# A change to a kernel

A Trainium2 kernel in Tile for eight cores. Each change is traced through the code before it is run; then its result is given, and at the end why.

## The inputs

From the reference program:

~~~python
kernel_name = 'mk_conv_preact_d2_conv_nchw16_9132c0'
~~~

The reference program's inputs, by name, type and shape, before any split over the cores:

~~~text
x: bfloat16 [4, 16, 256, 256]
L0_conv_conv_w: bfloat16 [400, 16, 3, 3]
L0_conv_conv_b: bfloat16 [400]
L1_conv_base_weight: bfloat16 [16, 16, 9, 9]
L1_conv_spline_weight: bfloat16 [16, 16, 9, 9, 8]
L1_conv_spline_scaler: bfloat16 [16, 16, 9, 9]
L1_conv_bias_weight: bfloat16 [16]
~~~

## The kernel

This version passes the check below.

~~~python
import numpy as np
import concourse.bass as bass
from concourse import mybir
from concourse.kernels.custom_comms.mesh import tile_mesh_allgather_device
BF = mybir.dt.bfloat16
F16 = mybir.dt.float16
F32 = mybir.dt.float32
ALU = mybir.AluOpType
ACT = mybir.ActivationFunctionType
AX = mybir.AxisListType
RING = [0, 1, 2, 3, 5, 6, 7, 8]
U_GROUPS = [
    [(6, 1, 3), (11, 2, 2), (16, 1, 3)],
    [(0, 1, 5), (5, 5, 3)],
    [(20, 1, 5), (9, 5, 3)],
]
PITCH = 260
WROWS = 136
G8 = [list(range(8))]
SCALE = 1.0 / 256.0
PL = 66 * 256
def input_shard_spec():
    return {"x": (("core_a", "core_b"), None, None, None)}
def _tables():
    p = np.arange(128)
    ident = np.eye(128, dtype=np.float32)
    sel = np.zeros((128, 2, 32), np.float32)
    for r in range(2):
        sel[p, r, 16 * r + p % 16] = SCALE
    ca = p // 8
    cj = p % 16
    a1 = (ca[:, None] // 2 == ca[None, :] // 2) / 16.0
    a1j = (ca[:, None] // 2 == cj[None, :] // 2) / 16.0
    a2 = (cj[:, None] // 2 == cj[None, :] // 2) / 16.0
    mats = np.concatenate([a1, a1j, a2], axis=1).astype(np.float32)
    small = np.concatenate([ident, sel.reshape(128, 64)], axis=1)
    tab = np.zeros((8, 128, 40), np.float32)
    hf = p // 64
    f = (p // 16) % 4
    dd = np.array([0, 2, 1, 3])[f]
    z = 1.5 - f
    a = np.abs(np.abs(z) - 2)
    g0 = np.maximum(2 - a, 0) ** 3 - 4 * np.maximum(1 - a, 0) ** 3
    gm0 = g0 * (z >= 0)
    for core in range(8):
        h = core & 1
        t = tab[core]
        for k in range(8):
            t[:, k] = 0.5 if k // 2 == core // 2 else 0.0
        m0 = np.where(hf == 0, float(h == 1), 1.0)
        m1 = np.where(hf == 1, float(h == 0), 1.0)
        t[:, 8], t[:, 9] = m0, m1
        t[:, 10], t[:, 11] = g0 * (1 - m0), g0 * (1 - m1)
        t[:, 12], t[:, 13] = gm0 * (1 - m0), gm0 * (1 - m1)
        t[:, 14] = np.where((hf == 0) & (dd == 0) & (h == 0), 0.0, 1.0)
        t[:, 15] = np.where((hf == 1) & (dd == 3) & (h == 1), 0.0, 1.0)
        t[:, 16] = np.where((p // 16) % 2 == 0, float(h == 1), float(h == 0))
        t[:, 17] = 1.5 - f
        t[:, 18] = (f - 1.5) / 2.5
        t[:, 19], t[:, 20] = g0, gm0
        for s in range(4):
            t[:, 25 + s] = dd == s
    return small, mats, tab
def kernel(tc, ins, outs):
    nc = tc.nc
    x, out = ins["x"], outs[0]
    cw, cb = ins["L0_conv_conv_w"], ins["L0_conv_conv_b"]
    bw, sw = ins["L1_conv_base_weight"], ins["L1_conv_spline_weight"]
    sc, bias = ins["L1_conv_spline_scaler"], ins["L1_conv_bias_weight"]
    small_np, mats_np, tab_np = _tables()
    small_d = nc.inline_tensor(small_np, name="small_tab")
    mats_d = nc.inline_tensor(mats_np, name="mats_tab")
    tab_d = nc.inline_tensor(tab_np, name="core_tab")
    xw = nc.dram_tensor("xw_pad", [16, WROWS, PITCH], BF)
    x1d = nc.dram_tensor("x1_rows", [2, 16, 66, 256], BF)
    wspl_d = nc.dram_tensor("w_spline", [2, 4, 16, 144], F16)
    wbase_d = nc.dram_tensor("w_base", [16, 144], F16)
    mine_d = nc.dram_tensor("mine_rows", [16, 128, 256], BF)
    gath = nc.dram_tensor("gath_rows", [8, 16, 128, 256], BF)
    pid = nc.sync.partition_id()
    h128 = (pid % 2) * 128
    h128a = (nc.scalar.partition_id() % 2) * 128
    ctx = tc.sbuf_pool(name="const", bufs=1)
    const = ctx.__enter__()
    small = const.tile([128, 192], F32, name="small")
    mats = const.tile([128, 384], F32, name="mats")
    tab = const.tile([128, 40], F32, name="tab")
    ident = const.tile([128, 128], BF, name="ident")
    sel = const.tile([128, 2, 32], BF, name="sel")
    bias_p = const.tile([128, 1], F32, name="bias_p")
    bias_b = const.tile([128, 1], BF, name="bias_b")
    w1 = const.tile([128, 384], BF, name="w1")
    w2 = const.tile([128, 128], BF, name="w2")
    xj = const.tile([128, 8, 2, 256], BF, name="xj")
    xc = const.tile([128, 8, 2, 256], BF, name="xc")
    xh = const.tile([32, 256], BF, name="xh")
    xch = const.tile([32, 256], BF, name="xch")
    x1 = const.tile([128, 8, 2, 256], BF, name="x1")
    x1h = const.tile([32, 256], BF, name="x1h")
    st2 = const.tile([128, 8, 6], F32, name="st2")
    wt = const.tile([128, 2, 4, 3, 32], F16, name="wt")
    ws = const.tile([128, 3, 32], F16, name="ws")
    eps1 = const.tile([128, 1], F32, name="eps1")
    warm = const.tile([128, 1], F32, name="warm")
    nc.vector.memset(eps1[:], 1e-5)
    nc.scalar.activation(warm[:], eps1[:], ACT.Sqrt)
    with tc.sbuf_pool(name="init", bufs=1) as ini, tc.psum_pool(name="psi", bufs=1) as psi:
        xa = ini.tile([128, 16, 512], BF, name="xa")
        xs = x[0].rearrange("c (s r) w -> (c s) (r w)", s=8)
        for k in range(4):
            nc.sync.dma_start(xa[:, 4 * k:4 * k + 4, :].rearrange("p a b -> p (a b)"), xs[:, 2048 * k:2048 * (k + 1)])
        xo = ini.tile([128, 16, 256], BF, name="xo")
        own = x[0, :, bass.ds(h128, 128), :]
        nc.sync.dma_start(xo[:], own.rearrange("c (s r) w -> c s r w", s=8))
        hl = ini.tile([32, 4, 256], BF, name="hl")
        nc.sync.dma_start(hl[:], bass.AP(x, 124 * 256, [[1024, 2], [65536, 16], [256, 4], [1, 256]]))
        nc.sync.dma_start(xh[:], bass.AP(x, 127 * 256, [[256, 2], [65536, 16], [1, 256]]))
        nc.sync.dma_start(tab[:], tab_d[bass.ds(pid, 1), :, :].rearrange("a p k -> (a p) k"))
        nc.gpsimd.dma_start(small[:], small_d[:, :])
        nc.gpsimd.dma_start(mats[:], mats_d[:, :])
        nc.gpsimd.tensor_copy(ident[:], small[:, 0:128])
        nc.gpsimd.tensor_copy(sel[:].rearrange("p a b -> p (a b)"), small[:, 128:192])
        wn = ini.tile([128, 3, 144], BF, name="wn")
        wr = ini.tile([128, 144], BF, name="wr")
        bn = ini.tile([128, 3], BF, name="bn")
        br = ini.tile([128, 1], BF, name="br")
        for t in range(3):
            k0 = 0
            for (u0, us, n) in U_GROUPS[t]:
                nc.scalar.dma_start(wn[16 * k0:16 * (k0 + n), t, :], bass.AP(cw, u0 * 144, [[us * 144, n], [3600, 16], [1, 144]]))
                nc.scalar.dma_start(bn[16 * k0:16 * (k0 + n), t:t + 1], bass.AP(cb, u0, [[us, n], [25, 16], [1, 1]]))
                k0 += n
        nc.scalar.dma_start(wr[:], bass.AP(cw, 12 * 144, [[0, 8], [3600, 16], [1, 144]]))
        nc.scalar.dma_start(br[:], bass.AP(cb, 12, [[0, 8], [25, 16], [1, 1]]))
        st = ini.tile([128, 16, 6], F32, name="st")
        for k in range(16):
            nc.vector.bn_stats(st[:, k, :], xa[:, k, :])
        mv = ini.tile([128, 2], F32, name="mv")
        nc.vector.bn_aggr(mv[:], st[:].rearrange("p a b -> p (a b)"))
        me = ini.tile([128, 2], F32, name="me")
        nc.vector.tensor_copy(me[:, 0:1], mv[:, 0:1])
        nc.vector.scalar_tensor_tensor(me[:, 1:2], mv[:, 0:1], mv[:, 0:1], mv[:, 1:2], ALU.mult, ALU.add)
        pm = psi.tile([128, 2, 2], F32, name="pm")
        nc.tensor.matmul(pm[:, 0, :], lhsT=mats[:, 0:128], rhs=me[:], start=True, stop=True)
        nc.tensor.matmul(pm[:, 1, :], lhsT=mats[:, 128:256], rhs=me[:], start=True, stop=True)
        gs = ini.tile([128, 2, 2], F32, name="gs")
        nc.vector.tensor_copy(gs[:], pm[:])
        va = ini.tile([128, 2], F32, name="va")
        nc.vector.tensor_mul(va[:], gs[:, :, 0], gs[:, :, 0])
        nc.vector.tensor_sub(va[:], gs[:, :, 1], va[:])
        sd = ini.tile([128, 2], F32, name="sd")
        nc.scalar.activation(sd[:], va[:], ACT.Sqrt, bias=eps1[:])
        rs = ini.tile([128, 2], F32, name="rs")
        nc.vector.reciprocal(rs[:], sd[:])
        nb = ini.tile([128, 2], F32, name="nb")
        nc.vector.scalar_tensor_tensor(nb[:], gs[:, :, 0], -1.0, rs[:], ALU.mult, ALU.mult)
        xn = ini.tile([128, 16, PITCH], BF, name="xn")
        nc.gpsimd.memset(xn[:, :, 0:2], 0.0)
        nc.gpsimd.memset(xn[:, :, 258:260], 0.0)
        hn = ini.tile([32, 4, PITCH], BF, name="hn")
        nc.gpsimd.memset(hn[:], 0.0)
        nc.vector.tensor_scalar(xn[:, :, 2:258], xo[:], rs[:, 0:1], nb[:, 0:1], ALU.mult, ALU.add)
        nc.sync.dma_start(xw[:, 4:132, :].rearrange("c (s r) w -> c s (r w)", s=8), xn[:].rearrange("p r w -> p (r w)"))
        hs = ini.tile([32, 2], F32, name="hs")
        nc.vector.tensor_mul(hs[:, 0:1], rs[0:32, 1:2], tab[0:32, 16:17])
        nc.vector.tensor_mul(hs[:, 1:2], nb[0:32, 1:2], tab[0:32, 16:17])
        nc.vector.tensor_scalar(hn[:, :, 2:258], hl[:], hs[:, 0:1], hs[:, 1:2], ALU.mult, ALU.add)
        nc.sync.dma_start(bass.AP(xw, 0, [[132 * PITCH, 2], [WROWS * PITCH, 16], [1, 4 * PITCH]]), hn[:].rearrange("p r w -> p (r w)"))
        wd = ini.tile([128, 3, 145], BF, name="wd")
        for t in range(3):
            wv = wn[:, t, :].rearrange("p (c k) -> p k c", k=9)
            rv = wr[:].rearrange("p (c k) -> p k c", k=9)
            dv = wd[:, t, 0:144].rearrange("p (k c) -> p k c", k=9)
            nc.vector.tensor_sub(dv[:, 0:4, :], wv[:, 0:4, :], rv[:, 0:4, :])
            nc.vector.tensor_sub(dv[:, 4:8, :], wv[:, 5:9, :], rv[:, 5:9, :])
            nc.vector.tensor_sub(dv[:, 8:9, :], wv[:, 4:5, :], rv[:, 4:5, :])
            nc.vector.tensor_sub(wd[:, t, 144:145], bn[:, t:t + 1], br[:])
        pw1 = psi.tile([128, 384], F32, name="pw1")
        pw2 = psi.tile([128, 128], F32, name="pw2")
        nc.gpsimd.memset(w2[:], 0.0)
        for t in range(3):
            nc.tensor.matmul(pw1[:, 128 * t:128 * t + 128], lhsT=wd[:, t, 0:128], rhs=ident[:], start=True, stop=True)
        for t in range(3):
            nc.tensor.matmul(pw2[32 * t:32 * t + 17, :], lhsT=wd[:, t, 128:145], rhs=ident[:], start=True, stop=True)
        nc.vector.tensor_copy(w1[:], pw1[:])
        for t in range(3):
            nc.vector.tensor_copy(w2[32 * t:32 * t + 17, :], pw2[32 * t:32 * t + 17, :])
        for j in range(4):
            for r in range(2):
                for q in range(2):
                    src = x[0, :, bass.ds(h128a + (4 * j + 2 * q + r), 113), :]
                    src = bass.AP(src.tensor, src.offset, [[65536, 16], [16 * 256, 8], [1, 256]])
                    nc.scalar.dma_start(xj[32 * j + 16 * r:32 * j + 16 * r + 16, :, q, :], src)
        cs = ini.tile([128, 2], F32, name="cs")
        nc.vector.tensor_scalar(cs[:, 0:1], rs[:, 1:2], SCALE, None, ALU.mult)
        nc.vector.tensor_scalar(cs[:, 1:2], nb[:, 1:2], SCALE, None, ALU.mult)
        nc.vector.tensor_scalar(xch[:], xh[:], cs[0:32, 0:1], cs[0:32, 1:2], ALU.mult, ALU.add)
        nc.vector.tensor_scalar(xc[:].rearrange("p a b c -> p (a b c)"), xj[:].rearrange("p a b c -> p (a b c)"), cs[:, 0:1], cs[:, 1:2], ALU.mult, ALU.add)
        swt = ini.tile([128, 2, 9, 72], BF, name="swt")
        sct = ini.tile([128, 2, 9, 9], BF, name="sct")
        bwt = ini.tile([128, 2, 9, 9], BF, name="bwt")
        for oo in range(2):
            nc.gpsimd.dma_start(swt[:, oo].rearrange("p k n -> p (k n)"), bass.AP(sw, oo * 10368, [[648, 16], [20736, 8], [1, 648]]))
            nc.gpsimd.dma_start(sct[:, oo].rearrange("p k n -> p (k n)"), bass.AP(sc, oo * 1296, [[81, 16], [2592, 8], [1, 81]]))
            nc.gpsimd.dma_start(bwt[:, oo].rearrange("p k n -> p (k n)"), bass.AP(bw, oo * 1296, [[81, 16], [2592, 8], [1, 81]]))
        nc.gpsimd.dma_start(bias_b[:], bass.AP(bias, 0, [[0, 8], [1, 16], [1, 1]]))
        nc.gpsimd.tensor_copy(bias_p[:], bias_b[:])
        prod = ini.tile([128, 18, 9, 8], F32, name="prod")
        nc.gpsimd.tensor_tensor(
            prod[:],
            swt[:].rearrange("p o k (n s) -> p (o k) n s", s=8),
            sct[:].rearrange("p o k n -> p (o k) n").unsqueeze(3).to_broadcast([128, 18, 9, 8]),
            ALU.mult,
        )
        acc = ini.tile([128, 2, 72], F32, name="acc")
        bac = ini.tile([128, 2, 9], F32, name="bac")
        pv = prod[:].rearrange("p (o k) n s -> p o k (n s)", o=2)
        nc.gpsimd.tensor_add(acc[:], pv[:, :, 0, :], pv[:, :, 1, :])
        nc.gpsimd.tensor_add(bac[:], bwt[:, :, 0, :], bwt[:, :, 1, :])
        for k in range(2, 9):
            nc.gpsimd.tensor_add(acc[:], acc[:], pv[:, :, k, :])
            nc.gpsimd.tensor_add(bac[:], bac[:], bwt[:, :, k, :])
        av = acc[:].rearrange("p o (n s) -> p (o n) s", s=8)
        dif = ini.tile([128, 18, 4], F32, name="dif")
        nc.gpsimd.tensor_sub(dif[:], av[:, :, 4:8], av[:, :, 0:4])
        lh = ini.tile([128, 2, 4, 18], F16, name="lh")
        nc.gpsimd.tensor_scalar(lh[:, 0].rearrange("p f m -> p m f"), av[:, :, 0:4], 1.0 / 6.0, None, ALU.mult)
        nc.gpsimd.tensor_scalar(lh[:, 1].rearrange("p f m -> p m f"), dif[:], 1.0 / 6.0, None, ALU.mult)
        bh = ini.tile([128, 18], F16, name="bh")
        nc.gpsimd.tensor_copy(bh[:], bac[:].rearrange("p o n -> p (o n)"))
        nc.gpsimd.dma_start(bass.AP(wspl_d, 0, [[18, 128], [2304, 8], [1, 18]]), lh[:].rearrange("p a f m -> p (a f) m"))
        nc.gpsimd.dma_start(bass.AP(wbase_d, 0, [[18, 128], [1, 18]]), bh[:])
        wv_ = ini.tile([128, 2, 16, 9], F16, name="wv_")
        wb_ = ini.tile([128, 16, 9], F16, name="wb_")
        for hf in range(2):
            nc.gpsimd.dma_start(wv_[64 * hf:64 * hf + 64].rearrange("p a o n -> p a (o n)"), bass.AP(wspl_d, 0, [[144, 64], [9216, 2], [1, 144]]))
        nc.gpsimd.dma_start(wb_[:].rearrange("p o n -> p (o n)"), bass.AP(wbase_d, 0, [[0, 8], [144, 16], [1, 144]]))
        nc.gpsimd.memset(wt[:], 0.0)
        wsf = ini.tile([128, 3, 2, 16], F32, name="wsf")
        mk2 = ini.tile([128, 3, 16], F32, name="mk2")
        for r in range(2):
            for fi in range(2):
                for dy in range(3):
                    nc.gpsimd.tensor_copy(wt[:, fi, r + dy, :, 16 * r:16 * r + 16], wv_[:, fi, :, 3 * dy:3 * dy + 3].rearrange("p o x -> p x o"))
            for dy in range(3):
                d = r + dy
                dst = mk2[:] if dy else wsf[:, :, r, :]
                nc.gpsimd.tensor_scalar(dst, wb_[:, :, 3 * dy:3 * dy + 3].rearrange("p o n -> p n o"), tab[:, 25 + d:26 + d], None, ALU.mult)
                if dy:
                    nc.gpsimd.tensor_add(wsf[:, :, r, :], wsf[:, :, r, :], mk2[:])
        nc.gpsimd.tensor_copy(ws[:].rearrange("p a b -> p (a b)"), wsf[:].rearrange("p a r b -> p (a r b)"))
    tctx = tc.sbuf_pool(name="t23", bufs=1, reuse_waits="tile")
    tp = tctx.__enter__()
    t2 = tp.tile([128, 2, 33, 256], BF, name="t2")
    t3 = tp.tile([128, 32, 256], BF, name="t3")
    def load_t2(hf, par, k0, n):
        q = 64 * hf
        o = (32 * hf + k0) * 256 + (16 * PL if par == 0 else 256)
        nc.sync.dma_start(t2[q:q + 64, par, k0:k0 + n, :].rearrange("p r w -> p (r w)"), bass.AP(x1d, o, [[0, 4], [PL, 16], [1, n * 256]]))
    def load_t3(hf, p0, n):
        for i in range(2):
            q = 64 * hf + 32 * i
            o = (32 * hf + p0) * 256 + (256 if i else 16 * PL)
            nc.sync.dma_start(t3[q:q + 32, p0:p0 + n, :].rearrange("p r w -> p (r w)"), bass.AP(x1d, o, [[256, 2], [PL, 16], [1, n * 256]]))
    with (
        tc.sbuf_pool(name="s1", bufs=2, reuse_waits="tile") as s1,
        tc.sbuf_pool(name="s1c", bufs=1, reuse_waits="tile") as s1c,
        tc.sbuf_pool(name="s1e", bufs=7, reuse_waits="tile") as s1e,
        tc.psum_pool(name="pl", bufs=2, reuse_waits="tile") as pl,
        tc.psum_pool(name="pr", bufs=1, reuse_waits="tile") as pr,
    ):
        xcts = []
        for i in range(2):
            t_ = s1c.tile([128, 16, PITCH], BF, name=f"xct{i}")
            nc.gpsimd.memset(t_[:], 1.0)
            xcts.append(t_)
        plane = WROWS * PITCH
        def offsets(t):
            res = []
            for (u0, us, n) in U_GROUPS[t]:
                dy, dx = u0 // 5 - 2, u0 % 5 - 2
                step = 1 if us == 1 else (2 if us == 2 else PITCH)
                res.append((dy, dx, step, n))
            return res
        def k1_(lg, pt, rows, first):
            for t in range(3):
                nc.tensor.matmul(lg[:, t, :], lhsT=w1[:, 128 * t:128 * t + 128], rhs=pt[:, 0, rows, 0:256], start=first, stop=not first)
        def k2_(lg, xt, rows, first):
            for t in range(3):
                nc.tensor.matmul(lg[:, t, :], lhsT=w2[32 * t:32 * t + 17, :], rhs=xt[32 * t:32 * t + 17, rows, 0:256], start=first, stop=not first)
        def post(lg, pt, rows):
            e = s1e.tile([128, 3, 512], BF, name="e")
            ex = s1e.tile([128, 3, 512], BF, name="ex")
            nc.scalar.activation(e[:], lg[:], ACT.Exp)
            nc.vector.tensor_mul(
                ex[:].rearrange("p t (r w) -> p t r w", w=256),
                e[:].rearrange("p t (r w) -> p t r w", w=256),
                pt[:, :, rows, 0:256],
            )
            return e, ex
        def finish(num, den, np_, n, xcv, xv, dst):
            y = s1.tile([128, 512], F32, name="y")
            nx = s1.tile([128, 512], F32, name="nx")
            nc.vector.tensor_scalar(y[:np_, :n], den, SCALE, None, ALU.add)
            nc.vector.tensor_add(nx[:np_, :n], num, xcv)
            nc.vector.reciprocal(y[:np_, :n], y[:np_, :n])
            nc.gpsimd.tensor_mul(nx[:np_, :n], nx[:np_, :n], y[:np_, :n])
            nc.gpsimd.tensor_add(dst, nx[:np_, :n], xv)
        def load_group(gi):
            pt = s1.tile([128, 3, 16, PITCH], BF, name="pt")
            xt = xcts[gi % 2]
            row0 = 16 * gi + 4
            for t in range(3):
                k0 = 0
                for (dy, dx, step, n) in offsets(t):
                    o = (row0 + dy) * PITCH + dx + 2
                    nc.sync.dma_start(
                        pt[16 * k0:16 * (k0 + n), t, :, :].rearrange("p r w -> p (r w)"),
                        bass.AP(xw, o, [[step, n], [plane, 16], [1, 16 * PITCH]]),
                    )
                    k0 += n
                nc.sync.dma_start(
                    xt[32 * t:32 * t + 16, :, :].rearrange("p r w -> p (r w)"),
                    bass.AP(xw, row0 * PITCH + 2, [[plane, 16], [1, 16 * PITCH]]),
                )
            return pt, xt
        pt = s1.tile([128, 3, 16, PITCH], BF, name="pt")
        xt = xcts[1]
        for t in range(3):
            k0 = 0
            for (dy, dx, step, n) in offsets(t):
                for i, row in enumerate((3, 132)):
                    o = (row + dy) * PITCH + dx + 2
                    nc.sync.dma_start(pt[16 * k0:16 * (k0 + n), t, i, 0:256], bass.AP(xw, o, [[step, n], [plane, 16], [1, 256]]))
                k0 += n
            nc.sync.dma_start(xt[32 * t:32 * t + 16, 0:2, 0:256], bass.AP(xw, 3 * PITCH + 2, [[plane, 16], [129 * PITCH, 2], [1, 256]]))
        groups = {}
        with tc.manual_schedule(engines={mybir.EngineType.PE}):
            rows = slice(0, 2)
            lg = pl.tile([128, 3, 512], F32, name="lg")
            k1_(lg, pt, rows, True)
            k2_(lg, xt, rows, False)
            e, ex = post(lg, pt, rows)
            num = pr.tile([128, 512], F32, name="num")
            den = pr.tile([128, 512], F32, name="den")
            for ps, src in ((den, e), (num, ex)):
                for r in range(2):
                    for t in range(3):
                        nc.tensor.matmul(ps[0:32, 0:256], lhsT=sel[:, r, :], rhs=src[:, t, 256 * r:256 * r + 256], start=(r == 0 and t == 0), stop=(r == 1 and t == 2))
            finish(num[0:32, 0:256], den[0:32, 0:256], 32, 256, xch[:], xh[:], x1h[:])
            nc.sync.dma_start(bass.AP(x1d, 16 * PL, [[PL, 16], [1, 256]]), x1h[0:16, :])
            nc.sync.dma_start(bass.AP(x1d, 65 * 256, [[PL, 16], [1, 256]]), x1h[16:32, :])
            es = {}
            acc_ps = {}
            def sel_units(S, half):
                gi, r = S // 2, S % 2
                if r == 0 and half == 0:
                    acc_ps[gi] = (pr.tile([128, 512], F32, name="den"), pr.tile([128, 512], F32, name="num"))
                ps = acc_ps[gi][half]
                for t in range(3):
                    for j in range(4):
                        nc.tensor.matmul(ps[32 * j:32 * j + 32, :], lhsT=sel[:, r, :], rhs=es[4 * S + j][half][:, t, :], start=(r == 0 and t == 0), stop=(r == 1 and t == 2))
                if r == 1 and half == 1:
                    den, num = acc_ps.pop(gi)
                    fl = lambda v: v[:, gi, :, :].rearrange("p m w -> p (m w)")
                    finish(num[:], den[:], 128, 512, fl(xc), fl(xj), fl(x1))
                    nc.vector.bn_stats(st2[:, gi, :], fl(x1))
                    nc.sync.dma_start(
                        bass.AP(x1d, (8 * gi + 1) * 256, [[512, 4], [PL, 32], [1, 512]]),
                        x1[:, gi, :, :].rearrange("p m w -> p (m w)"))
                    hf, g = gi // 4, gi % 4
                    if gi == 0:
                        load_t2(0, 0, 0, 1)
                        load_t2(1, 1, 32, 1)
                    load_t2(hf, 0, 8 * g + 1, 8)
                    load_t2(hf, 1, 8 * g, 8)
                    if gi == 3:
                        load_t2(1, 0, 0, 1)
                    if gi == 4:
                        load_t2(0, 1, 32, 1)
                    for (h_, p0, n) in {1: [(0, 0, 15)], 4: [(0, 15, 17), (1, 0, 7)], 6: [(1, 7, 16)], 7: [(1, 23, 9)]}.get(gi, []):
                        load_t3(h_, p0, n)
            for n in range(0, 64, 2):
                S, j = n // 4, n % 4
                gi, r = S // 2, S % 2
                if r == 0 and j == 0:
                    groups[gi] = load_group(gi)
                pt, xt = groups[gi]
                ra = slice(4 * j + r, 4 * j + 4, 2)
                rb = slice(4 * j + 4 + r, 4 * j + 8, 2)
                lga = pl.tile([128, 3, 512], F32, name="lg")
                k1_(lga, pt, ra, True)
                k2_(lga, xt, ra, False)
                es[n] = post(lga, pt, ra)
                lgb = pl.tile([128, 3, 512], F32, name="lg")
                k2_(lgb, xt, rb, True)
                k1_(lgb, pt, rb, False)
                es[n + 1] = post(lgb, pt, rb)
                if S:
                    sel_units(S - 1, j // 2)
            sel_units(15, 0)
            sel_units(15, 1)
    with (
        tc.sbuf_pool(name="s2", bufs=1, reuse_waits="tile") as s2,
        tc.sbuf_pool(name="s2w", bufs=2, reuse_waits="tile") as s2w,
        tc.psum_pool(name="p2", bufs=2) as p2,
        tc.psum_pool(name="p2s", bufs=1) as p2s,
    ):
        mv = s2.tile([128, 2], F32, name="mv2")
        nc.vector.bn_aggr(mv[:], st2[:].rearrange("p a b -> p (a b)"))
        me = s2.tile([128, 2], F32, name="me2")
        nc.vector.tensor_copy(me[:, 0:1], mv[:, 0:1])
        nc.vector.scalar_tensor_tensor(me[:, 1:2], mv[:, 0:1], mv[:, 0:1], mv[:, 1:2], ALU.mult, ALU.add)
        ev = s2.tile([128, 8, 2], F32, name="ev")
        tile_mesh_allgather_device(tc, ev[:], me[:], "R p f -> S p R f", replica_groups=G8)
        em = s2.tile([128, 2, 8], F32, name="em")
        nc.vector.tensor_mul(em[:], ev[:].rearrange("p r k -> p k r"), tab[:, 0:8].unsqueeze(1).to_broadcast([128, 2, 8]))
        ms = s2.tile([128, 2], F32, name="ms")
        nc.vector.tensor_reduce(ms[:], em[:], axis=AX.X, op=ALU.add)
        pm = p2s.tile([128, 2], F32, name="pm2")
        nc.tensor.matmul(pm[:], lhsT=mats[:, 256:384], rhs=ms[:], start=True, stop=True)
        gs = s2.tile([128, 2], F32, name="gs2")
        nc.vector.tensor_copy(gs[:], pm[:])
        va = s2.tile([128, 1], F32, name="va2")
        nc.vector.tensor_mul(va[:], gs[:, 0:1], gs[:, 0:1])
        nc.vector.tensor_sub(va[:], gs[:, 1:2], va[:])
        sd = s2.tile([128, 1], F32, name="sd2")
        nc.scalar.activation(sd[:], va[:], ACT.Sqrt, bias=eps1[:])
        rs = s2.tile([128, 1], F32, name="rs2")
        nc.vector.reciprocal(rs[:], sd[:])
        nb = s2.tile([128, 1], F32, name="nb2")
        nc.vector.scalar_tensor_tensor(nb[:], gs[:, 0:1], -1.0, rs[:], ALU.mult, ALU.mult)
        zs = s2.tile([128, 1], F32, name="zs")
        nc.vector.tensor_scalar(zs[:], rs[:], 2.5, None, ALU.mult)
        zb = s2.tile([128, 1], F32, name="zb")
        nc.vector.tensor_scalar(zb[:], nb[:], 2.5, tab[:, 17:18], ALU.mult, ALU.add)
        th = s2.tile([128, 1], F32, name="th")
        nc.vector.tensor_mul(th[:], sd[:], tab[:, 18:19])
        nc.vector.tensor_add(th[:], th[:], gs[:, 0:1])
        NG = 2 + 66 * 258
        gt = s2.tile([128, NG], F16, name="gt")
        gm = s2.tile([128, NG], F16, name="gm")
        sl = s2.tile([128, 2 + 32 * 258], F16, name="sl")
        gv = gt[:, 2:].rearrange("p (a r w) -> p a r w", a=2, w=258)
        mv_ = gm[:, 2:].rearrange("p (a r w) -> p a r w", a=2, w=258)
        sv = sl[:, 2:].rearrange("p (r w) -> p r w", w=258)
        zero = s2.tile([128, 132], F16, name="zero")
        nc.gpsimd.memset(zero[:], 0.0)
        z66 = zero[:].rearrange("p (r k) -> p r k", k=2)
        nc.gpsimd.tensor_scalar(gt[:, 0:2], zero[:, 0:2], tab[:, 19:20], None, ALU.add)
        nc.gpsimd.tensor_scalar(gt[:, 2:].rearrange("p (r w) -> p r w", w=258)[:, :, 256:258], z66, tab[:, 19:20], None, ALU.add)
        nc.gpsimd.tensor_scalar(gm[:, 0:2], zero[:, 0:2], tab[:, 20:21], None, ALU.add)
        nc.gpsimd.tensor_scalar(gm[:, 2:].rearrange("p (r w) -> p r w", w=258)[:, :, 256:258], z66, tab[:, 20:21], None, ALU.add)
        nc.gpsimd.memset(sl[:, 0:2], 0.0)
        nc.gpsimd.memset(sv[:, :, 256:258], 0.0)
        for k in range(4):
            nc.scalar.activation(sv[:, 8 * k:8 * k + 8, 0:256], t3[:, 8 * k:8 * k + 8, :], ACT.Silu, bias=nb[:], scale=rs[:])
        nc.vector.tensor_scalar(sv[:, 0, 0:256], sv[:, 0, 0:256], tab[:, 14:15], None, ALU.mult)
        nc.vector.tensor_scalar(sv[:, 31, 0:256], sv[:, 31, 0:256], tab[:, 15:16], None, ALU.mult)
        def feat(k0, kn):
            tin = t2[:, :, k0:k0 + kn, :]
            go, mo = gv[:, :, k0:k0 + kn, 0:256], mv_[:, :, k0:k0 + kn, 0:256]
            ts = [s2w.tile([128, 2, 4, 256], F16, name=nm) for nm in ("fa", "fw", "fw2", "fy2")]
            a, w, w2q, y2 = [t_[:, :, :kn, :] for t_ in ts]
            nc.scalar.activation(a, tin, ACT.Abs, bias=zb[:], scale=zs[:])
            nc.vector.tensor_scalar(mo, tin, th[:], None, ALU.is_ge)
            nc.vector.tensor_scalar(a, a, 2.0, None, ALU.subtract)
            ai = a.bitcast(mybir.dt.int16)
            nc.vector.tensor_scalar(ai, ai, 0x7FFF, None, ALU.bitwise_and)
            nc.vector.tensor_scalar(w, a, 2.0, 2.0, ALU.min, ALU.subtract)
            nc.vector.tensor_scalar(a, a, 1.0, 1.0, ALU.min, ALU.subtract)
            nc.scalar.activation(w2q, w, ACT.Square)
            nc.scalar.activation(y2, a, ACT.Square, scale=2.0)
            nc.vector.tensor_mul(w2q, w2q, w)
            nc.vector.tensor_mul(y2, y2, a)
            nc.vector.tensor_sub(go, y2, w2q)
            nc.gpsimd.tensor_mul(mo, mo, go)
        def fix(par, row, mc, c0, c1):
            nc.vector.tensor_scalar(gv[:, par, row, 0:256], gv[:, par, row, 0:256], tab[:, mc:mc + 1], tab[:, c0:c0 + 1], ALU.mult, ALU.add)
            nc.vector.tensor_scalar(mv_[:, par, row, 0:256], mv_[:, par, row, 0:256], tab[:, mc:mc + 1], tab[:, c1:c1 + 1], ALU.mult, ALU.add)
        feat_rows = [
            [(0, 3), (3, 3), (6, 3)],
            [(9, 4), (13, 4)],
            [(17, 4), (21, 4)],
            [(25, 4), (29, 4)],
        ]
        for st in range(4):
            for k0, kn in feat_rows[st]:
                feat(k0, kn)
            if st == 0:
                fix(0, 0, 8, 10, 12)
            if st == 3:
                fix(1, 32, 9, 11, 13)
            pss = [p2.tile([128, 512], F32, name=f"ps{hf}") for hf in range(2)]
            passes = [(sl, ws[:, dx, :], None, dx) for dx in range(3)]
            for fi, src in ((0, gt), (1, gm)):
                for d in range(4):
                    for dx in range(3):
                        passes.append((src, wt[:, fi, d, dx, :], d, dx))
            for pi, (src, wv, d, dx) in enumerate(passes):
                for j in range(4):
                    for hf in range(2):
                        p0 = 64 * hf
                        if d is None:
                            o, rstep = 2 + (8 * st + 2 * j) * 258 + dx - 1, 258
                        else:
                            o, rstep = 2 + ((d % 2) * 33 + 8 * st + 2 * j + d // 2) * 258 + dx - 1, 258
                        b0 = src[p0:p0 + 64, o:o + 256]
                        rhs = bass.AP(b0.tensor, b0.offset, [list(b0.ap[0]), [rstep, 2], [1, 256]])
                        nc.tensor.matmul(pss[hf][32 * j:32 * j + 32, :], lhsT=wv[p0:p0 + 64, :], rhs=rhs, start=(pi == 0), stop=(pi == len(passes) - 1))
            for hf in range(2):
                o_ = s2w.tile([128, 2, 256], BF, name="o_")
                nc.vector.scalar_tensor_tensor(
                    o_[:].rearrange("p a b -> p (a b)"), pss[hf][:], bias_p[:],
                    x1[:, 4 * hf + st, :, :].rearrange("p a b -> p (a b)"), ALU.add, ALU.add)
                for j in range(4):
                    for r in range(2):
                        p0 = 32 * j + 16 * r
                        nc.sync.dma_start(
                            bass.AP(mine_d, (64 * hf + 16 * st + 4 * j + r) * 256, [[128 * 256, 16], [512, 2], [1, 256]]),
                            o_[p0:p0 + 16, :, :],
                        )
        with tc.collective(replica_groups=G8, shared_outs=[gath[:, :, :, :]], sems=1) as cc:
            (recv,) = cc.sems
            inc = cc.remote_dma_broadcast_einops(
                gath[:, :, :, :].rearrange("r c y w -> (r c y w)").rearrange("(a b) -> a b", a=1024), mine_d[:, :, :].rearrange("c y w -> (c y w)").rearrange("(a b) -> a b", a=128),
                remote_sem=recv, repeat="R p f -> S (R p) f")
            cc.wait_inc(recv, inc, acquire=[gath[:, :, :, :]])
        for b in range(4):
            for h in range(2):
                eng = nc.sync if h else nc.gpsimd
                eng.dma_start(out[b, :, 128 * h:128 * h + 128, :].rearrange("c y w -> c (y w)"), gath[2 * b + h, :, :, :].rearrange("c y w -> c (y w)"))
    tctx.__exit__(None, None, None)
    ctx.__exit__(None, None, None)
~~~

## The check

Each version is built for the chip and then run in the instruction-level simulator with its race detector on. The run must end, and the outputs must be finite and agree with the reference within bounds. A version can fail by a data race, a semaphore race, a deadlock, NaN or inf, wrong values, a read of memory that it has not written, or a refusal by the build. The simulator fills memory that was never written with NaN and refuses most reads of bytes that still belong to an earlier tile. Tile gives a tile its slot at its first write; tiles of one tag take their slots in the order in which the code first writes them, while other ready work may be reordered; a deadlock over slots is found when the kernel is built. The race detector takes semaphore waits and drains, with what follows from them, as order. Queue order serves between TensorE's matmuls and transposes, except in the row-tile case below; on another engine it does not order a compute instruction's write after an earlier compute instruction's read, whatever the distance. It also counts as data races, when nothing orders them, two engines on one PSUM bank and 32-partition quadrant, reads included; two matmuls from different row tiles of one tiling mode into one bank and quadrant; and two Pool instructions in which different Q7 cores both read or both write the same 16 partitions, the cores being counted from each operand's start partition. A wait on an engine's compute instruction covers its earlier compute instructions. Most reads of SBUF or PSUM bytes last written under another tensor's name are refused, padding included.

## Change 1, to the kernel above

~~~diff
--- before.py
+++ after.py
@@ -1,3 +1,4 @@
+import ml_dtypes
 import numpy as np
 import concourse.bass as bass
 from concourse import mybir
@@ -19,11 +20,11 @@
 G8 = [list(range(8))]
 SCALE = 1.0 / 256.0
 PL = 66 * 256
+TW = 488
 def input_shard_spec():
     return {"x": (("core_a", "core_b"), None, None, None)}
 def _tables():
     p = np.arange(128)
-    ident = np.eye(128, dtype=np.float32)
     sel = np.zeros((128, 2, 32), np.float32)
     for r in range(2):
         sel[p, r, 16 * r + p % 16] = SCALE
@@ -33,8 +34,14 @@
     a1j = (ca[:, None] // 2 == cj[None, :] // 2) / 16.0
     a2 = (cj[:, None] // 2 == cj[None, :] // 2) / 16.0
     mats = np.concatenate([a1, a1j, a2], axis=1).astype(np.float32)
-    small = np.concatenate([ident, sel.reshape(128, 64)], axis=1)
-    tab = np.zeros((8, 128, 40), np.float32)
+    ul = [u0 + us * k for grp in U_GROUPS for (u0, us, n) in grp for k in range(n)]
+    perm = np.zeros((100, 4, 24, 16), np.float32)
+    for pp in range(100):
+        for i in range(4):
+            c, u = 4 * i + pp // 25, pp % 25
+            for k, uu in enumerate(ul):
+                perm[pp, i, k, c] = float(u == uu) - float(u == 12)
+    tab = np.zeros((8, 128, TW), np.float32)
     hf = p // 64
     f = (p // 16) % 4
     dd = np.array([0, 2, 1, 3])[f]
@@ -60,17 +67,20 @@
         t[:, 19], t[:, 20] = g0, gm0
         for s in range(4):
             t[:, 25 + s] = dd == s
-    return small, mats, tab
+    tab[:, :, 40:104] = sel.reshape(128, 64)
+    tab[:, :, 104:488] = mats
+    return perm.reshape(100, 4 * 384).astype(ml_dtypes.bfloat16), tab
 def kernel(tc, ins, outs):
     nc = tc.nc
     x, out = ins["x"], outs[0]
     cw, cb = ins["L0_conv_conv_w"], ins["L0_conv_conv_b"]
     bw, sw = ins["L1_conv_base_weight"], ins["L1_conv_spline_weight"]
     sc, bias = ins["L1_conv_spline_scaler"], ins["L1_conv_bias_weight"]
-    small_np, mats_np, tab_np = _tables()
-    small_d = nc.inline_tensor(small_np, name="small_tab")
-    mats_d = nc.inline_tensor(mats_np, name="mats_tab")
+    perm_np, tab_np = _tables()
+    perm_d = nc.inline_tensor(perm_np, name="perm_tab")
     tab_d = nc.inline_tensor(tab_np, name="core_tab")
+    xwh = nc.dram_tensor("x_halo", [16, 2, 5 * PITCH], BF)
+    xjd = nc.dram_tensor("x_rows", [2, 16, 64, 256], BF)
     xw = nc.dram_tensor("xw_pad", [16, WROWS, PITCH], BF)
     x1d = nc.dram_tensor("x1_rows", [2, 16, 66, 256], BF)
     wspl_d = nc.dram_tensor("w_spline", [2, 4, 16, 144], F16)
@@ -79,13 +89,12 @@
     gath = nc.dram_tensor("gath_rows", [8, 16, 128, 256], BF)
     pid = nc.sync.partition_id()
     h128 = (pid % 2) * 128
-    h128a = (nc.scalar.partition_id() % 2) * 128
+    pida = nc.scalar.partition_id()
+    h128a = (pida % 2) * 128
     ctx = tc.sbuf_pool(name="const", bufs=1)
     const = ctx.__enter__()
-    small = const.tile([128, 192], F32, name="small")
-    mats = const.tile([128, 384], F32, name="mats")
-    tab = const.tile([128, 40], F32, name="tab")
-    ident = const.tile([128, 128], BF, name="ident")
+    tab = const.tile([128, TW], F32, name="tab")
+    mats = tab[:, 104:488]
     sel = const.tile([128, 2, 32], BF, name="sel")
     bias_p = const.tile([128, 1], F32, name="bias_p")
     bias_b = const.tile([128, 1], BF, name="bias_b")
@@ -112,26 +121,38 @@
         xo = ini.tile([128, 16, 256], BF, name="xo")
         own = x[0, :, bass.ds(h128, 128), :]
         nc.sync.dma_start(xo[:], own.rearrange("c (s r) w -> c s r w", s=8))
-        hl = ini.tile([32, 4, 256], BF, name="hl")
-        nc.sync.dma_start(hl[:], bass.AP(x, 124 * 256, [[1024, 2], [65536, 16], [256, 4], [1, 256]]))
-        nc.sync.dma_start(xh[:], bass.AP(x, 127 * 256, [[256, 2], [65536, 16], [1, 256]]))
-        nc.sync.dma_start(tab[:], tab_d[bass.ds(pid, 1), :, :].rearrange("a p k -> (a p) k"))
-        nc.gpsimd.dma_start(small[:], small_d[:, :])
-        nc.gpsimd.dma_start(mats[:], mats_d[:, :])
-        nc.gpsimd.tensor_copy(ident[:], small[:, 0:128])
-        nc.gpsimd.tensor_copy(sel[:].rearrange("p a b -> p (a b)"), small[:, 128:192])
-        wn = ini.tile([128, 3, 144], BF, name="wn")
-        wr = ini.tile([128, 144], BF, name="wr")
-        bn = ini.tile([128, 3], BF, name="bn")
-        br = ini.tile([128, 1], BF, name="br")
+        hl = ini.tile([32, 5, 256], BF, name="hl")
+        nc.sync.dma_start(hl[:].rearrange("p r w -> p (r w)"), bass.AP(x, 125 * 256, [[256, 2], [65536, 16], [1, 1280]]))
+        nc.scalar.dma_start(tab[:], tab_d[bass.ds(pida, 1), :, :].rearrange("a p k -> (a p) k"))
+        wn = ini.tile([100, 4, 144], BF, name="wn")
+        wr = ini.tile([100, 4, 145], BF, name="wr")
+        bn = ini.tile([100, 4, 1], BF, name="bn")
+        perm = ini.tile([100, 4, 384], BF, name="perm")
+        nc.scalar.dma_start(wn[:], bass.AP(cw, 0, [[144, 100], [14400, 4], [1, 144]]))
+        nc.scalar.dma_start(perm[:].rearrange("p i m -> p (i m)"), perm_d[:, :])
+        nc.gpsimd.dma_start(bn[:], bass.AP(cb, 0, [[1, 100], [100, 4], [1, 1]]))
+        for r in range(2):
+            src = x[0, :, bass.ds(h128a, 128), :]
+            src = bass.AP(src.tensor, src.offset + r * 256, [[65536, 16], [512, 64], [1, 256]])
+            nc.scalar.dma_start(xjd[r, :, :, :], src)
+        nc.gpsimd.tensor_copy(sel[:].rearrange("p a b -> p (a b)"), tab[:, 40:104])
+        wv = wn[:].rearrange("p i (c k) -> p i k c", k=9)
+        rv = wr[:, :, 0:144].rearrange("p i (k c) -> p i k c", k=9)
+        for a_, b_, n in ((0, 0, 4), (4, 5, 4), (8, 4, 1)):
+            for i in range(4):
+                nc.gpsimd.tensor_copy(rv[:, i, a_:a_ + n, :], wv[:, i, b_:b_ + n, :])
+        nc.gpsimd.tensor_copy(wr[:, :, 144:145], bn[:])
+        pw1 = psi.tile([128, 384], F32, name="pw1")
+        pw2 = psi.tile([128, 128], F32, name="pw2")
+        nc.gpsimd.memset(w2[:], 0.0)
+        for i in range(4):
+            nc.tensor.matmul(pw1[:], lhsT=wr[:, i, 0:128], rhs=perm[:, i, :], start=(i == 0), stop=(i == 3))
         for t in range(3):
-            k0 = 0
-            for (u0, us, n) in U_GROUPS[t]:
-                nc.scalar.dma_start(wn[16 * k0:16 * (k0 + n), t, :], bass.AP(cw, u0 * 144, [[us * 144, n], [3600, 16], [1, 144]]))
-                nc.scalar.dma_start(bn[16 * k0:16 * (k0 + n), t:t + 1], bass.AP(cb, u0, [[us, n], [25, 16], [1, 1]]))
-                k0 += n
-        nc.scalar.dma_start(wr[:], bass.AP(cw, 12 * 144, [[0, 8], [3600, 16], [1, 144]]))
-        nc.scalar.dma_start(br[:], bass.AP(cb, 12, [[0, 8], [25, 16], [1, 1]]))
+            for i in range(4):
+                nc.tensor.matmul(pw2[32 * t:32 * t + 17, :], lhsT=wr[:, i, 128:145], rhs=perm[:, i, 128 * t:128 * t + 128], start=(i == 0), stop=(i == 3))
+        nc.scalar.copy(w1[:], pw1[:])
+        for t in range(3):
+            nc.scalar.copy(w2[32 * t:32 * t + 17, :], pw2[32 * t:32 * t + 17, :])
         st = ini.tile([128, 16, 6], F32, name="st")
         for k in range(16):
             nc.vector.bn_stats(st[:, k, :], xa[:, k, :])
@@ -157,45 +178,31 @@
         xn = ini.tile([128, 16, PITCH], BF, name="xn")
         nc.gpsimd.memset(xn[:, :, 0:2], 0.0)
         nc.gpsimd.memset(xn[:, :, 258:260], 0.0)
-        hn = ini.tile([32, 4, PITCH], BF, name="hn")
+        hn = ini.tile([32, 5, PITCH], BF, name="hn")
         nc.gpsimd.memset(hn[:], 0.0)
+        hm = ini.tile([32, 3, PITCH], BF, name="hm")
+        nc.gpsimd.memset(hm[:], 0.0)
         nc.vector.tensor_scalar(xn[:, :, 2:258], xo[:], rs[:, 0:1], nb[:, 0:1], ALU.mult, ALU.add)
         nc.sync.dma_start(xw[:, 4:132, :].rearrange("c (s r) w -> c s (r w)", s=8), xn[:].rearrange("p r w -> p (r w)"))
         hs = ini.tile([32, 2], F32, name="hs")
         nc.vector.tensor_mul(hs[:, 0:1], rs[0:32, 1:2], tab[0:32, 16:17])
         nc.vector.tensor_mul(hs[:, 1:2], nb[0:32, 1:2], tab[0:32, 16:17])
-        nc.vector.tensor_scalar(hn[:, :, 2:258], hl[:], hs[:, 0:1], hs[:, 1:2], ALU.mult, ALU.add)
-        nc.sync.dma_start(bass.AP(xw, 0, [[132 * PITCH, 2], [WROWS * PITCH, 16], [1, 4 * PITCH]]), hn[:].rearrange("p r w -> p (r w)"))
-        wd = ini.tile([128, 3, 145], BF, name="wd")
-        for t in range(3):
-            wv = wn[:, t, :].rearrange("p (c k) -> p k c", k=9)
-            rv = wr[:].rearrange("p (c k) -> p k c", k=9)
-            dv = wd[:, t, 0:144].rearrange("p (k c) -> p k c", k=9)
-            nc.vector.tensor_sub(dv[:, 0:4, :], wv[:, 0:4, :], rv[:, 0:4, :])
-            nc.vector.tensor_sub(dv[:, 4:8, :], wv[:, 5:9, :], rv[:, 5:9, :])
-            nc.vector.tensor_sub(dv[:, 8:9, :], wv[:, 4:5, :], rv[:, 4:5, :])
-            nc.vector.tensor_sub(wd[:, t, 144:145], bn[:, t:t + 1], br[:])
-        pw1 = psi.tile([128, 384], F32, name="pw1")
-        pw2 = psi.tile([128, 128], F32, name="pw2")
-        nc.gpsimd.memset(w2[:], 0.0)
-        for t in range(3):
-            nc.tensor.matmul(pw1[:, 128 * t:128 * t + 128], lhsT=wd[:, t, 0:128], rhs=ident[:], start=True, stop=True)
-        for t in range(3):
-            nc.tensor.matmul(pw2[32 * t:32 * t + 17, :], lhsT=wd[:, t, 128:145], rhs=ident[:], start=True, stop=True)
-        nc.vector.tensor_copy(w1[:], pw1[:])
-        for t in range(3):
-            nc.vector.tensor_copy(w2[32 * t:32 * t + 17, :], pw2[32 * t:32 * t + 17, :])
+        nc.vector.tensor_scalar(hm[:, :, 2:258], hl[:, 1:4, :], hs[:, 0:1], hs[:, 1:2], ALU.mult, ALU.add)
+        for s_ in range(2):
+            nc.sync.dma_start(
+                bass.AP(xw, (2 if s_ == 0 else 132) * PITCH, [[WROWS * PITCH, 16], [1, 2 * PITCH]]),
+                hm[16 * s_:16 * s_ + 16, s_:s_ + 2, :].rearrange("p r w -> p (r w)"))
+        nc.gpsimd.tensor_scalar(hn[:, :, 2:258], hl[:], rs[0:32, 1:2], nb[0:32, 1:2], ALU.mult, ALU.add)
+        nc.gpsimd.dma_start(xwh[:, :, :].rearrange("c s m -> s c m"), hn[:].rearrange("p r w -> p (r w)"))
+        nc.gpsimd.tensor_copy(xh[:], hl[:, 2, :])
         for j in range(4):
-            for r in range(2):
-                for q in range(2):
-                    src = x[0, :, bass.ds(h128a + (4 * j + 2 * q + r), 113), :]
-                    src = bass.AP(src.tensor, src.offset, [[65536, 16], [16 * 256, 8], [1, 256]])
-                    nc.scalar.dma_start(xj[32 * j + 16 * r:32 * j + 16 * r + 16, :, q, :], src)
+            nc.gpsimd.dma_start(xj[32 * j:32 * j + 32, :, :, :].rearrange("p g q w -> p g (q w)"), bass.AP(xjd, j * 512, [[16384, 32], [2048, 8], [1, 512]]))
         cs = ini.tile([128, 2], F32, name="cs")
         nc.vector.tensor_scalar(cs[:, 0:1], rs[:, 1:2], SCALE, None, ALU.mult)
         nc.vector.tensor_scalar(cs[:, 1:2], nb[:, 1:2], SCALE, None, ALU.mult)
-        nc.vector.tensor_scalar(xch[:], xh[:], cs[0:32, 0:1], cs[0:32, 1:2], ALU.mult, ALU.add)
-        nc.vector.tensor_scalar(xc[:].rearrange("p a b c -> p (a b c)"), xj[:].rearrange("p a b c -> p (a b c)"), cs[:, 0:1], cs[:, 1:2], ALU.mult, ALU.add)
+        nc.gpsimd.tensor_scalar(xch[:], xh[:], cs[0:32, 0:1], cs[0:32, 1:2], ALU.mult, ALU.add)
+        for g in range(8):
+            nc.gpsimd.tensor_scalar(xc[:, g].rearrange("p b c -> p (b c)"), xj[:, g].rearrange("p b c -> p (b c)"), cs[:, 0:1], cs[:, 1:2], ALU.mult, ALU.add)
         swt = ini.tile([128, 2, 9, 72], BF, name="swt")
         sct = ini.tile([128, 2, 9, 9], BF, name="sct")
         bwt = ini.tile([128, 2, 9, 9], BF, name="bwt")
@@ -251,6 +258,8 @@
         nc.gpsimd.tensor_copy(ws[:].rearrange("p a b -> p (a b)"), wsf[:].rearrange("p a r b -> p (a r b)"))
     tctx = tc.sbuf_pool(name="t23", bufs=1, reuse_waits="tile")
     tp = tctx.__enter__()
+    ynx = [[tp.tile([128, 512], F32, name=f"{nm}{i}") for nm in ("y", "nx")] for i in range(2)]
+    fcount = [0]
     t2 = tp.tile([128, 2, 33, 256], BF, name="t2")
     t3 = tp.tile([128, 32, 256], BF, name="t3")
     def load_t2(hf, par, k0, n):
@@ -282,34 +291,40 @@
                 step = 1 if us == 1 else (2 if us == 2 else PITCH)
                 res.append((dy, dx, step, n))
             return res
-        def k1_(lg, pt, rows, first):
+        def k1_(lg, rp, first):
             for t in range(3):
-                nc.tensor.matmul(lg[:, t, :], lhsT=w1[:, 128 * t:128 * t + 128], rhs=pt[:, 0, rows, 0:256], start=first, stop=not first)
-        def k2_(lg, xt, rows, first):
+                nc.tensor.matmul(lg[:, t, :], lhsT=w1[:, 128 * t:128 * t + 128], rhs=rp, start=first, stop=not first)
+        def k2_(lg, rx, first):
             for t in range(3):
-                nc.tensor.matmul(lg[:, t, :], lhsT=w2[32 * t:32 * t + 17, :], rhs=xt[32 * t:32 * t + 17, rows, 0:256], start=first, stop=not first)
-        def post(lg, pt, rows):
+                nc.tensor.matmul(lg[:, t, :], lhsT=w2[32 * t:32 * t + 17, :], rhs=rx[32 * t:32 * t + 17], start=first, stop=not first)
+        def post(lg, px):
             e = s1e.tile([128, 3, 512], BF, name="e")
             ex = s1e.tile([128, 3, 512], BF, name="ex")
             nc.scalar.activation(e[:], lg[:], ACT.Exp)
             nc.vector.tensor_mul(
                 ex[:].rearrange("p t (r w) -> p t r w", w=256),
                 e[:].rearrange("p t (r w) -> p t r w", w=256),
-                pt[:, :, rows, 0:256],
+                px,
             )
             return e, ex
         def finish(num, den, np_, n, xcv, xv, dst):
-            y = s1.tile([128, 512], F32, name="y")
-            nx = s1.tile([128, 512], F32, name="nx")
+            y, nx = ynx[fcount[0] % 2]
+            fcount[0] += 1
             nc.vector.tensor_scalar(y[:np_, :n], den, SCALE, None, ALU.add)
             nc.vector.tensor_add(nx[:np_, :n], num, xcv)
             nc.vector.reciprocal(y[:np_, :n], y[:np_, :n])
             nc.gpsimd.tensor_mul(nx[:np_, :n], nx[:np_, :n], y[:np_, :n])
             nc.gpsimd.tensor_add(dst, nx[:np_, :n], xv)
+        def load_xt(xt, src, o, pl_, run):
+            for t in range(3):
+                nc.sync.dma_start(
+                    xt[32 * t:32 * t + 16, :, :].rearrange("p r w -> p (r w)")[:, 0:run],
+                    bass.AP(src, o, [[pl_, 16], [1, run]]))
         def load_group(gi):
             pt = s1.tile([128, 3, 16, PITCH], BF, name="pt")
             xt = xcts[gi % 2]
             row0 = 16 * gi + 4
+            load_xt(xt, xw, row0 * PITCH + 2, plane, 16 * PITCH)
             for t in range(3):
                 k0 = 0
                 for (dy, dx, step, n) in offsets(t):
@@ -319,37 +334,37 @@
                         bass.AP(xw, o, [[step, n], [plane, 16], [1, 16 * PITCH]]),
                     )
                     k0 += n
-                nc.sync.dma_start(
-                    xt[32 * t:32 * t + 16, :, :].rearrange("p r w -> p (r w)"),
-                    bass.AP(xw, row0 * PITCH + 2, [[plane, 16], [1, 16 * PITCH]]),
-                )
             return pt, xt
-        pt = s1.tile([128, 3, 16, PITCH], BF, name="pt")
-        xt = xcts[1]
-        for t in range(3):
-            k0 = 0
-            for (dy, dx, step, n) in offsets(t):
-                for i, row in enumerate((3, 132)):
-                    o = (row + dy) * PITCH + dx + 2
-                    nc.sync.dma_start(pt[16 * k0:16 * (k0 + n), t, i, 0:256], bass.AP(xw, o, [[step, n], [plane, 16], [1, 256]]))
-                k0 += n
-            nc.sync.dma_start(xt[32 * t:32 * t + 16, 0:2, 0:256], bass.AP(xw, 3 * PITCH + 2, [[plane, 16], [129 * PITCH, 2], [1, 256]]))
+        def load_halo():
+            pt = s1.tile([128, 3, 16, PITCH], BF, name="pt")
+            pv = pt[:].rearrange("p t r w -> p t (r w)")
+            for t in range(3):
+                k0 = 0
+                for (dy, dx, step, n) in offsets(t):
+                    nc.sync.dma_start(
+                        pv[16 * k0:16 * (k0 + n), t, 0:1556],
+                        bass.AP(xwh, (2 + dy) * PITCH + dx + 2, [[step, n], [10 * PITCH, 16], [1, 1556]]))
+                    k0 += n
+            load_xt(xcts[1], xwh, 2 * PITCH + 2, 10 * PITCH, 1556)
+            return pt
         groups = {}
         with tc.manual_schedule(engines={mybir.EngineType.PE}):
-            rows = slice(0, 2)
+            pt = load_halo()
+            hv = lambda v: v.rearrange("p (s w) -> p s w", s=2)[:, :, 0:256]
             lg = pl.tile([128, 3, 512], F32, name="lg")
-            k1_(lg, pt, rows, True)
-            k2_(lg, xt, rows, False)
-            e, ex = post(lg, pt, rows)
-            num = pr.tile([128, 512], F32, name="num")
-            den = pr.tile([128, 512], F32, name="den")
-            for ps, src in ((den, e), (num, ex)):
-                for r in range(2):
-                    for t in range(3):
-                        nc.tensor.matmul(ps[0:32, 0:256], lhsT=sel[:, r, :], rhs=src[:, t, 256 * r:256 * r + 256], start=(r == 0 and t == 0), stop=(r == 1 and t == 2))
-            finish(num[0:32, 0:256], den[0:32, 0:256], 32, 256, xch[:], xh[:], x1h[:])
-            nc.sync.dma_start(bass.AP(x1d, 16 * PL, [[PL, 16], [1, 256]]), x1h[0:16, :])
-            nc.sync.dma_start(bass.AP(x1d, 65 * 256, [[PL, 16], [1, 256]]), x1h[16:32, :])
+            k1_(lg, hv(pt[:, 0].rearrange("p r w -> p (r w)")[:, 0:2600]), True)
+            k2_(lg, hv(xcts[1][:].rearrange("p r w -> p (r w)")[:, 0:2600]), False)
+            he, hex_ = post(lg, pt[:].rearrange("p t r w -> p t (r w)")[:, :, 0:2600].rearrange("p t (s w) -> p t s w", s=2)[:, :, :, 0:256])
+            def halo_sel():
+                num = pr.tile([128, 512], F32, name="num")
+                den = pr.tile([128, 512], F32, name="den")
+                for ps, src in ((den, he), (num, hex_)):
+                    for r in range(2):
+                        for t in range(3):
+                            nc.tensor.matmul(ps[0:32, 0:256], lhsT=sel[:, r, :], rhs=src[:, t, 256 * r:256 * r + 256], start=(r == 0 and t == 0), stop=(r == 1 and t == 2))
+                finish(num[0:32, 0:256], den[0:32, 0:256], 32, 256, xch[:], xh[:], x1h[:])
+                nc.gpsimd.dma_start(bass.AP(x1d, 16 * PL, [[PL, 16], [1, 256]]), x1h[0:16, :])
+                nc.gpsimd.dma_start(bass.AP(x1d, 65 * 256, [[PL, 16], [1, 256]]), x1h[16:32, :])
             es = {}
             acc_ps = {}
             def sel_units(S, half):
@@ -365,21 +380,9 @@
                     fl = lambda v: v[:, gi, :, :].rearrange("p m w -> p (m w)")
                     finish(num[:], den[:], 128, 512, fl(xc), fl(xj), fl(x1))
                     nc.vector.bn_stats(st2[:, gi, :], fl(x1))
-                    nc.sync.dma_start(
+                    nc.gpsimd.dma_start(
                         bass.AP(x1d, (8 * gi + 1) * 256, [[512, 4], [PL, 32], [1, 512]]),
                         x1[:, gi, :, :].rearrange("p m w -> p (m w)"))
-                    hf, g = gi // 4, gi % 4
-                    if gi == 0:
-                        load_t2(0, 0, 0, 1)
-                        load_t2(1, 1, 32, 1)
-                    load_t2(hf, 0, 8 * g + 1, 8)
-                    load_t2(hf, 1, 8 * g, 8)
-                    if gi == 3:
-                        load_t2(1, 0, 0, 1)
-                    if gi == 4:
-                        load_t2(0, 1, 32, 1)
-                    for (h_, p0, n) in {1: [(0, 0, 15)], 4: [(0, 15, 17), (1, 0, 7)], 6: [(1, 7, 16)], 7: [(1, 23, 9)]}.get(gi, []):
-                        load_t3(h_, p0, n)
             for n in range(0, 64, 2):
                 S, j = n // 4, n % 4
                 gi, r = S // 2, S % 2
@@ -389,13 +392,15 @@
                 ra = slice(4 * j + r, 4 * j + 4, 2)
                 rb = slice(4 * j + 4 + r, 4 * j + 8, 2)
                 lga = pl.tile([128, 3, 512], F32, name="lg")
-                k1_(lga, pt, ra, True)
-                k2_(lga, xt, ra, False)
-                es[n] = post(lga, pt, ra)
+                k1_(lga, pt[:, 0, ra, 0:256], True)
+                k2_(lga, xt[:, ra, 0:256], False)
+                es[n] = post(lga, pt[:, :, ra, 0:256])
                 lgb = pl.tile([128, 3, 512], F32, name="lg")
-                k2_(lgb, xt, rb, True)
-                k1_(lgb, pt, rb, False)
-                es[n + 1] = post(lgb, pt, rb)
+                k2_(lgb, xt[:, rb, 0:256], True)
+                k1_(lgb, pt[:, 0, rb, 0:256], False)
+                es[n + 1] = post(lgb, pt[:, :, rb, 0:256])
+                if n == 0:
+                    halo_sel()
                 if S:
                     sel_units(S - 1, j // 2)
             sel_units(15, 0)
@@ -406,6 +411,18 @@
         tc.psum_pool(name="p2", bufs=2) as p2,
         tc.psum_pool(name="p2s", bufs=1) as p2s,
     ):
+        load_t2(0, 0, 0, 9)
+        load_t2(0, 1, 0, 9)
+        load_t2(1, 0, 0, 9)
+        load_t2(1, 1, 0, 9)
+        for k_ in range(3):
+            for hf in range(2):
+                load_t3(hf, 8 * k_, 8)
+            for hf in range(2):
+                load_t2(hf, 0, 8 * k_ + 9, 8)
+                load_t2(hf, 1, 8 * k_ + 9, 8)
+        for hf in range(2):
+            load_t3(hf, 24, 8)
         mv = s2.tile([128, 2], F32, name="mv2")
         nc.vector.bn_aggr(mv[:], st2[:].rearrange("p a b -> p (a b)"))
         me = s2.tile([128, 2], F32, name="me2")
~~~

### Trace

1. The hunks, in order.
   - `_tables` drops `ident`, adds `perm` (100 x 1536, bf16), and folds `sel` and `mats` into `tab` (TW = 488).
   - New DRAM buffers `xwh` [16,2,1300] and `xjd` [2,16,64,256]. `mats` becomes a view of `tab`.
   - Init: `hl` grows to five rows. Weight differencing moves into PE accumulation over `perm` into `pw1`/`pw2`, evacuated by ScalarE.
   - The halo writes of `xw` shrink to two rows per side. `hn` goes to `xwh`. `xj` passes through `xjd`. `xc`, `xch` and `xh` move to Pool.
   - `y`/`nx` become four fixed tiles in `t23`. `k1_`, `k2_` and `post` take views.
   - `load_halo` reads `xwh`. `halo_sel` moves after the first pair. Stores of `x1d` go to Pool. `t2`/`t3` loads move into the last scope.

2. Weights. `bass.AP(cw, 0, [[144, 100], [14400, 4], [1, 144]])` puts output channel 100i+p at (p, i). With channel = 25c+u, c = 4i+p//25 and u = p%25, as `perm` says. Columns 16k+c of `perm` run over the 24 units, eight per t, so 128t+16k+c matches `w1`. `wr` holds taps 0-3, 5-8, 4 and bias at column 144; columns 128:145 are tap 4 and bias. Each of the three `pw2` groups writes its own quadrant (32t, M=17), four matmuls with `start=(i == 0)`, one after the other. `pw1` is 384 fp32, one bank. K=100 starts at partition 0. Weights are right.

3. `sel` comes from `tab[:, 40:104]`, and `mats[:, 256:384]` is `tab[:, 360:488]`. Both are fp32 and written by the one `tab` DMA before use.

4. The centre rows. `hl` is x rows 125+s .. 129+s at partition 16s+c, so `hl[:, 2, :]` is row 127 or 128, the old `xh`. For `xw`, `hl[:, 1:4]` gives 126-128 for s=0, and `hm[..., 0:2]` supplies rows 126, 127 to xw rows 2, 3. For s=1, `hm[..., 1:3]` supplies 128, 129 to xw rows 132, 133. The masked scale in `hs` is the same column 16. Values agree with what stood there before.

5. `xwh` reads: is any read past the plane? `(2 + dy) * PITCH + dx + 2` with run 1556: the largest is u=24, 4*260+4+1556 = 2600, exactly the plane of 10*PITCH. `hn` was wholly memset and then filled, so all 2600 elements are written. The s=1 row lies 1300 on, and the view 0:2600 split by s=2 takes columns 0:256 and 1300:1556, both loaded. `xcts[1]` partition 32t+16 keeps the memset ones. The unmasked halo on the side outside the image is finite and is later multiplied by 0 through `fix` and columns 14 and 15.

6. `xj`: `j*512` with [16384,32],[2048,8],[1,512] gives half-row 8g+2j+q of parity r, which is row 16g+4j+2q+r, the old one. `xjd` is filled for both r by the scalar DMAs; top row is 1+2*63 = 127, inside the 128.

7. Main group reads of `xw`, now that rows 0, 1, 134 and 135 have no writer. `xn` writes 4..131 and `hm` writes 2, 3, 132, 133. First trip, gi=0: row0 = 4, lowest dy = -2, dx+2 = 0: starts at row 2, element 0. That is written. Middle trip, gi=3: rows 50 to about 70, written.

8. Last trip, gi=7: row0 = 116. For `(20, 1, 5)` dy=2, dx=-2, so o = 118*260 = 30680 and the run is `16 * PITCH` = 4160. Lane k=0 ends at 34840 = 134*260, just inside row 133. Lanes k=1..4 start k elements later, because `[[step, n], ...]` has step 1, and end at 34840+k. They read elements 0..3 of row 134. Who writes those? Formerly `[1, 4 * PITCH]` from row 132 covered 132..135, pad zeros included. Now `2 * PITCH` from row 132 ends at 34840. Nobody writes row 134, so four lanes in each of 16 channels fetch bytes never written.

9. Do these bytes reach a result? In `pt` they land at flat positions 4160-k..4159, row 15 columns 256..259. `pt[:, 0, rb, 0:256]` and `pt[:, :, rb, 0:256]` stop at column 255. So the NaN would stay in padding; the arithmetic is not harmed. The DMA itself still reads the unwritten bytes, and a read of memory the kernel has not written is a failure by the check's own terms. `(9, 5, 3)` reaches dy=1 and ends at 133*260+4, inside row 133; `xt` ends at 132*260+2. Only this one DMA is touched.

10. Slots in stage one. PSUM: `pl` 2 x 3 banks plus `num` and `den`, eight banks. `he` takes one of seven `e` slots and frees after `halo_sel` at n=0, while only e0 and e1 are also out. `num`/`den` of the halo are read by `finish` before gi=0 writes them at S=1; that write waits on VectorE, whose reads do not depend on it. The halo `pt` is released after `post`, so group 1 gets its slot. No cycle.

11. Space in the last scope, padded to 32 bytes. `const` 31264; `t23` 8192+33792+16384 = 58368; `s2` 85472 (`gt`, `gm` 34080 each, `sl` 16544, `zero` 288, small ones 480); `s2w` 32768+2048 = 34816. Total 209920 against 212992, by the 208 KiB that the Trainium skill's SBUF page leaves after the descriptor scratch. It fits by about 3,000 bytes; what the allgather helper allocates is not printed.

12. Pool legality: the moved compute operations touch SBUF only, and every operand of theirs starts at partition 0, so each Q7 core keeps its own 16 partitions. `pw1` and `pw2` go out by ScalarE, as Pool could not read them.

13. `t2` loads: rows 0..8, then 9, 17 and 25 by eight, 33 in all; `t3` four by eight. `x1d` reads stay on rows 0..64 for parity 1 and 1..65 for parity 0, all written.

14. Weighing. Values, slots and space hold. The one fault found is certain on every schedule: the gi=7 DMA fetches elements 0..3 of `xw` row 134, which lost its writer. It would be harmless only if a copy of unwritten DRAM into unused padding went unnoticed. The forecast is a refused read of unwritten memory; NaN met on the way is the nearest alternative.

Verdict before the run: it reads memory that it has not written, or goes out of bounds (chance of passing: 27 in 100).

### Result

The version produced NaN or inf.

~~~text
concourse.bass_interp.WorkerFailure: Worker process crashed during simulation: 1 (exit code 1), 2 (exit code 1), 3 (exit code 1), 4 (exit code 1), 5 (exit code 1), 6 (exit code 1), 7 (exit code 1), 8 (exit code 1)
Worker 1 raised bass_rust.NonfiniteError: xw_pad has 160 nan elements, 0.04807692307692308%
(The other workers' errors are in this exception's `raised`, and on stderr.)
~~~

## Trying a fix

Step 8 found this. The message's 160 NaNs are 16 channels times 1+2+3+4 elements of `xw_pad` row 134; 0.0480769 per cent is 160 of the `(20, 1, 5)` load's 5*16*4160 = 332800 elements. Row 134 needs its zero writer back.

~~~diff
--- before.py
+++ after.py
@@ -181,5 +181,5 @@
         hn = ini.tile([32, 5, PITCH], BF, name="hn")
         nc.gpsimd.memset(hn[:], 0.0)
-        hm = ini.tile([32, 3, PITCH], BF, name="hm")
+        hm = ini.tile([32, 4, PITCH], BF, name="hm")
         nc.gpsimd.memset(hm[:], 0.0)
         nc.vector.tensor_scalar(xn[:, :, 2:258], xo[:], rs[:, 0:1], nb[:, 0:1], ALU.mult, ALU.add)
@@ -188,9 +188,9 @@
         nc.vector.tensor_mul(hs[:, 0:1], rs[0:32, 1:2], tab[0:32, 16:17])
         nc.vector.tensor_mul(hs[:, 1:2], nb[0:32, 1:2], tab[0:32, 16:17])
-        nc.vector.tensor_scalar(hm[:, :, 2:258], hl[:, 1:4, :], hs[:, 0:1], hs[:, 1:2], ALU.mult, ALU.add)
+        nc.vector.tensor_scalar(hm[:, 0:3, 2:258], hl[:, 1:4, :], hs[:, 0:1], hs[:, 1:2], ALU.mult, ALU.add)
         for s_ in range(2):
             nc.sync.dma_start(
-                bass.AP(xw, (2 if s_ == 0 else 132) * PITCH, [[WROWS * PITCH, 16], [1, 2 * PITCH]]),
-                hm[16 * s_:16 * s_ + 16, s_:s_ + 2, :].rearrange("p r w -> p (r w)"))
+                bass.AP(xw, (2 if s_ == 0 else 132) * PITCH, [[WROWS * PITCH, 16], [1, (2 + s_) * PITCH]]),
+                hm[16 * s_:16 * s_ + 16, s_:2 + 2 * s_, :].rearrange("p r w -> p (r w)"))
         nc.gpsimd.tensor_scalar(hn[:, :, 2:258], hl[:], rs[0:32, 1:2], nb[0:32, 1:2], ALU.mult, ALU.add)
         nc.gpsimd.dma_start(xwh[:, :, :].rearrange("c s m -> s c m"), hn[:].rearrange("p r w -> p (r w)"))
~~~

The fourth row of `hm` stays zero from its memset, and the s_=1 store now fills rows 132 to 134, so the longest load, ending at 134*260+4, reads written bytes only. The s_=0 store still stops before row 4, which `xn` owns. `hm` grows by 520 bytes per partition in `init`, which has room. What remains is a fault after group 7's load, most likely in the moved `t2` and `t3` loads or the last scope. Chance of passing: 85 in 100.

The patched version passed the check.

The patched version passed in the simulator; it was not run on a chip. The patch cures the fault and gives up no overlap and no part of the change. "Row 134 needs its zero writer back" is inexact: the kernel's store put zeros in elements 0 and 1 of that row, but normalised and masked image values in 2 and 3. The patch puts zeros in all four, and they land only in unused padding.

## Why change 1 failed

The rule that decides comes from the check and the message: a DMA source may not hold bytes that nothing has written, even where the copy lands in unused padding. Before the change `[1, 4 * PITCH]` from row 132 wrote rows 132 to 135 and so protected this load. On a chip the stray elements would stay in row 15, columns 256 to 259 of `pt`, and every consumer stops at `0:256`.

The trace in hindsight. Step 8 decided it. Step 9 rightly held that the values stay in padding, and the result confirms that the copy itself is checked.

Step 14 is off in form: it put a refused read of unwritten memory first, while the message is `NonfiniteError`, raised for NaN found in `xw_pad`; the step named NaN only as "the nearest alternative".

Step 11's sum recounts to 209920. It left open what the allgather helper allocates; the patched version keeps the printed tiles of that scope and builds, which settles that doubt. No run showed a second fault.

To carry over. When a change narrows a padded border write, recompute the first and the last flat element of every lane of every load from that buffer, lane offset included. A long contiguous run shifted by a few elements spills into the next row even when only padding receives it.
